# Token lists kept in SBUF and built with one-hot matmuls, one shared x1 buffer in DRAM with declared independence, and a rewritten block table in the Mamba + MoE kernel

A Trainium2 kernel in Tile, reviewed for correctness before it was run.

## The reference

~~~python
import numpy as np
import jax
import jax.numpy as jnp
def _softmax(x, axis=-1):
    return jax.nn.softmax(x, axis=axis)
def _gelu(x):
    return jax.nn.gelu(x, approximate=True)
def _silu(x):
    return jax.nn.silu(x)
def _sigmoid(x):
    return jax.nn.sigmoid(x)
def _layernorm(x, axis=-1, eps=1e-05):
    m = jnp.mean(x, axis=axis, keepdims=True)
    v = jnp.var(x, axis=axis, keepdims=True)
    return (x - m) / jnp.sqrt(v + eps)
def _scatter_add(tgt, idx, src, axis=0):
    return tgt.at[idx].add(src)
def _segment_sum(src, seg, n):
    return jax.ops.segment_sum(src, seg, n)
kernel_name = 'mk_seq_postln_d1_jaxref_r4_a0e41a'
def setup_inputs(seed: int=0):
    np.random.seed(seed)
    _w = jnp.asarray
    def _L0_attn_setup():
        import jax, jax.numpy as jnp
        import numpy as np
        D_MODEL, D_STATE, D_CONV, EXPAND = (256, 16, 4, 2)
        D_INNER = EXPAND * D_MODEL
        BATCH, SEQ = (2, 1024)
        key = jax.random.key(seed)
        ks = jax.random.split(key, 6)
        s = 0.02
        return {'input_tensor': jax.random.normal(ks[0], (BATCH, SEQ, D_MODEL), jnp.float32), 'W_in': jax.random.normal(ks[1], (D_MODEL, 2 * D_INNER), jnp.float32) * s, 'conv_w': jax.random.normal(ks[2], (D_INNER, 1, D_CONV), jnp.float32) * s, 'conv_b': jnp.zeros((D_INNER,), jnp.float32), 'W_x': jax.random.normal(ks[3], (D_INNER, 2 * D_STATE + 1), jnp.float32) * s, 'A_log': jnp.log(jnp.arange(1, D_STATE + 1, dtype=jnp.float32)), 'D_param': jnp.ones((D_INNER,), jnp.float32), 'W_out': jax.random.normal(ks[4], (D_INNER, D_MODEL), jnp.float32) * s}
    _L0_attn_in = _L0_attn_setup()
    def _L0_ffn_setup():
        import jax, jax.numpy as jnp
        import numpy as np
        D_MODEL, D_FF, N_EXP = (256, 1024, 8)
        key = jax.random.key(seed)
        ks = jax.random.split(key, 8)
        s = lambda fan_in: 1.0 / np.sqrt(fan_in)
        x = jax.random.normal(ks[0], (4, 512, D_MODEL), dtype=jnp.float32)
        Wr = jax.random.uniform(ks[1], (N_EXP, D_MODEL), jnp.float32, -s(D_MODEL), s(D_MODEL))
        br = jax.random.uniform(ks[2], (N_EXP,), jnp.float32, -s(D_MODEL), s(D_MODEL))
        W1 = jax.random.uniform(ks[3], (N_EXP, D_FF, D_MODEL), jnp.float32, -s(D_MODEL), s(D_MODEL))
        b1 = jax.random.uniform(ks[4], (N_EXP, D_FF), jnp.float32, -s(D_MODEL), s(D_MODEL))
        W2 = jax.random.uniform(ks[5], (N_EXP, D_MODEL, D_FF), jnp.float32, -s(D_FF), s(D_FF))
        b2 = jax.random.uniform(ks[6], (N_EXP, D_MODEL), jnp.float32, -s(D_FF), s(D_FF))
        return {'x': x, 'Wr': Wr, 'br': br, 'W1': W1, 'b1': b1, 'W2': W2, 'b2': b2}
    _L0_ffn_in = _L0_ffn_setup()
    _d = {'L0_attn_input_tensor': _L0_attn_in['input_tensor'], 'L0_attn_W_in': _L0_attn_in['W_in'], 'L0_attn_conv_w': _L0_attn_in['conv_w'], 'L0_attn_conv_b': _L0_attn_in['conv_b'], 'L0_attn_W_x': _L0_attn_in['W_x'], 'L0_attn_A_log': _L0_attn_in['A_log'], 'L0_attn_D_param': _L0_attn_in['D_param'], 'L0_attn_W_out': _L0_attn_in['W_out'], 'L0_ffn_Wr': _L0_ffn_in['Wr'], 'L0_ffn_br': _L0_ffn_in['br'], 'L0_ffn_W1': _L0_ffn_in['W1'], 'L0_ffn_b1': _L0_ffn_in['b1'], 'L0_ffn_W2': _L0_ffn_in['W2'], 'L0_ffn_b2': _L0_ffn_in['b2']}
    _x0 = _d['L0_attn_input_tensor']
    _d['L0_attn_input_tensor'] = jax.random.normal(jax.random.fold_in(jax.random.key(seed), 1), (1, 4096, 256), dtype=_x0.dtype)
    del _x0
    return _d
def reference(L0_attn_input_tensor, L0_attn_W_in, L0_attn_conv_w, L0_attn_conv_b, L0_attn_W_x, L0_attn_A_log, L0_attn_D_param, L0_attn_W_out, L0_ffn_Wr, L0_ffn_br, L0_ffn_W1, L0_ffn_b1, L0_ffn_W2, L0_ffn_b2):
    def _L0_attn_ref(input_tensor, W_in, conv_w, conv_b, W_x, A_log, D_param, W_out):
        import jax, jax.numpy as jnp
        import numpy as np
        D_MODEL, D_STATE, D_CONV, EXPAND = (256, 16, 4, 2)
        D_INNER = EXPAND * D_MODEL
        BATCH, SEQ = (2, 1024)
        b, seq, _ = input_tensor.shape
        n = D_STATE
        xz = input_tensor @ W_in
        conv_in, gated = (xz[..., :D_INNER], xz[..., D_INNER:])
        y = jax.lax.conv_general_dilated(conv_in.transpose(0, 2, 1), conv_w, window_strides=(1,), padding=[(D_CONV - 1, 0)], dimension_numbers=('NCH', 'OIH', 'NCH'), feature_group_count=D_INNER) + conv_b[None, :, None]
        convolved = jax.nn.silu(y.transpose(0, 2, 1))
        x_dbl = convolved @ W_x
        delta = jax.nn.softplus(x_dbl[..., :1])
        Bm = x_dbl[..., 1:1 + n]
        Cm = x_dbl[..., 1 + n:]
        A = -jnp.exp(A_log)
        deltaA = jnp.exp(delta * A)
        deltaBx = delta * Bm * convolved[..., :n]
        def step(h, inp):
            dA, dBx, c = inp
            h = dA * h + dBx
            return (h, jnp.sum(h * c, axis=-1))
        h0 = jnp.zeros((b, n), convolved.dtype)
        _, ys = jax.lax.scan(step, h0, (deltaA.transpose(1, 0, 2), deltaBx.transpose(1, 0, 2), Cm.transpose(1, 0, 2)))
        ssm_out = ys.T[:, :, None]
        skip_out = ssm_out + convolved * D_param
        gated_out = skip_out * jax.nn.silu(gated)
        return gated_out @ W_out
    def _L0_ffn_ref(x, Wr, br, W1, b1, W2, b2):
        import jax, jax.numpy as jnp
        import numpy as np
        D_MODEL, D_FF, N_EXP = (256, 1024, 8)
        B, S, D = x.shape
        xf = x.reshape(-1, D)
        logits = xf @ Wr.T + br
        expert_idx = jnp.argmax(logits, axis=-1)
        h = jax.nn.relu(jnp.einsum('td,efd->etf', xf, W1) + b1[:, None, :])
        y = jnp.einsum('etf,edf->etd', h, W2) + b2[:, None, :]
        out = y[expert_idx, jnp.arange(xf.shape[0])]
        return out.reshape(B, S, D)
    x = L0_attn_input_tensor
    x = _layernorm(x + _L0_attn_ref(x, L0_attn_W_in, L0_attn_conv_w, L0_attn_conv_b, L0_attn_W_x, L0_attn_A_log, L0_attn_D_param, L0_attn_W_out), axis=-1)
    x = _layernorm(x + _L0_ffn_ref(x, L0_ffn_Wr, L0_ffn_br, L0_ffn_W1, L0_ffn_b1, L0_ffn_W2, L0_ffn_b2), axis=-1)
    return x
_drawn_inputs = setup_inputs
def setup_inputs(seed=0):
    import zlib
    import numpy as np
    out = dict(_drawn_inputs(seed))
    spreads = {'L0_attn_conv_b': (0.0, 0.354), 'L0_attn_D_param': (1.0, 0.6)}
    factors = {'L0_attn_W_in': 3.15,
     'L0_attn_conv_w': 8.0,
     'L0_attn_W_x': 8.0,
     'L0_attn_A_log': 8.0,
     'L0_attn_W_out': 2.937,
     'L0_ffn_b1': 4.035,
     'L0_ffn_b2': 3.17}
    for name, (base, spread) in spreads.items():
        noise = np.random.default_rng([zlib.crc32(name.encode()), seed]).standard_normal(out[name].shape)
        drawn = base * np.exp(spread * noise) if base else spread * noise
        out[name] = jnp.asarray(drawn.astype(out[name].dtype))
    for name, factor in factors.items():
        out[name] = (out[name] * factor).astype(out[name].dtype)
    return out
~~~

## The kernel before

This version passed the check below.

~~~python
from contextlib import ExitStack
import concourse.bass as bass
import concourse.tile as tile
from concourse import mybir
from concourse._compat import with_exitstack
from concourse.masks import make_identity
F32 = mybir.dt.float32
I32 = mybir.dt.int32
BF16 = mybir.dt.bfloat16
AF = mybir.ActivationFunctionType
ALU = mybir.AluOpType
AX = mybir.AxisListType
PSUM = bass.MemoryType.PSUM
DRAM = bass.MemoryType.DRAM
P = 128
T, D = 4096, 256
DI, NS, KC = 512, 16, 4
NE, FF = 8, 1024
TB = 512
NB = T // TB
JT = TB // P
NT = T // P
DC = D // P
CC = DI // P
FC = FF // P
NSB = (T + NE * (P - 1)) // P
EARLY = {n: -(-(n * TB - NE * (P - 1)) // P) for n in (4, 6)}
AHEAD = 2
EPS = 1e-5
XW = 2 * NS + 1
O2 = DC * FF
OB = O2 + FC * D
OC = OB + FC
WROW = OC + D
RD, RB, RC = 0, 32, 64
NR = RC + NS
LOG_TERMS = 7
@with_exitstack
def mamba_moe(
    ctx: ExitStack,
    tc: tile.TileContext,
    x: bass.AP,
    xT: bass.AP,
    W_in: bass.AP,
    conv_w: bass.AP,
    conv_b: bass.AP,
    W_x: bass.AP,
    A_log: bass.AP,
    D_param: bass.AP,
    W_out: bass.AP,
    WrT: bass.AP,
    br: bass.AP,
    experts: bass.AP,
    out: bass.AP,
):
    nc = tc.nc
    const = ctx.enter_context(tc.tile_pool(name="const", bufs=1))
    dram = ctx.enter_context(tc.tile_pool(name="dram", bufs=1, space=DRAM))
    ps = ctx.enter_context(tc.tile_pool(name="ps", bufs=3, space=PSUM))
    def bank(tag, name, bufs=None):
        return ps.tile([P, 512], F32, tag=tag, name=name, bufs=bufs)
    x1d = dram.tile([T, D], F32, name="x1d")
    x1e = {n: dram.tile([n * TB, D], F32, name=f"x1e{n}") for n in EARLY}
    lists = dram.tile([NE * T, 1], F32, name="lists")
    win = const.tile([P, DC, 2 * DI], F32, name="win")
    for dc in range(DC):
        nc.sync.dma_start(win[:, dc, :], W_in[dc * P : (dc + 1) * P, :])
    cw = const.tile([P, CC, KC], F32, name="cw")
    nc.scalar.dma_start(cw, conv_w.rearrange("(c p) k -> p c k", p=P))
    cb = const.tile([P, CC], F32, name="cb")
    nc.scalar.dma_start(cb, conv_b)
    dp = const.tile([P, CC], F32, name="dp")
    nc.scalar.dma_start(dp, D_param)
    wx = const.tile([P, CC, XW], F32, name="wx")
    nc.scalar.dma_start(wx, W_x.rearrange("(c p) n -> p c n", p=P))
    al = const.tile([NS, 1], F32, name="al")
    nc.scalar.dma_start(al, A_log)
    wout = const.tile([P, CC, D], F32, name="wout")
    nc.scalar.dma_start(wout, W_out.rearrange("(c p) d -> p c d", p=P))
    wr = const.tile([P, DC, NE], F32, name="wr")
    nc.scalar.dma_start(wr, WrT.rearrange("(c p) e -> p c e", p=P))
    brb = const.tile([P, NE], F32, name="brb")
    nc.scalar.dma_start(brb, br.to_broadcast([P, NE]))
    ident = const.tile([P, P], F32, name="ident")
    make_identity(nc, ident)
    ones = const.tile([P, P], F32, name="ones")
    nc.gpsimd.memset(ones, 1.0)
    nega = const.tile([NS, 1], F32, name="nega")
    nc.scalar.activation(nega, al, AF.Exp)
    nc.vector.tensor_scalar(nega, nega, -1.0, None, ALU.mult)
    def iota(shape, pattern, base, channel, name):
        t = const.tile(shape, F32, name=name)
        nc.gpsimd.iota(
            t, pattern=pattern, base=base, channel_multiplier=channel,
            allow_small_or_imprecise_dtypes=True,
        )
        return t
    back = iota([P, NE], [[-1, NE]], NE, 0, "back")
    region = iota([P, NE], [[T, NE]], 0, 0, "region")
    part = iota([P, 1], [[0, 1]], 0, 1, "part")
    tok = iota([P, NT], [[P, NT]], 0, 1, "tok")
    first = iota([P, 1], [[0, 1]], 0, P, "first")
    free = const.tile([P, NE * T // P], F32, name="free")
    nc.gpsimd.memset(free, float(T))
    nc.scalar.dma_start(lists.rearrange("(p k) one -> p (k one)", p=P), free)
    tri = const.tile([P, P], F32, name="tri")
    nc.gpsimd.affine_select(
        tri, ones, pattern=[[1, P]], compare_op=ALU.is_gt, fill=0.0, base=0,
        channel_multiplier=-1,
    )
    trib = const.tile([P, P], BF16, name="trib")
    nc.vector.tensor_copy(trib, tri)
    oneb = const.tile([P, P], BF16, name="oneb")
    nc.vector.tensor_copy(oneb, ones)
    ones8 = const.tile([P, NE], F32, name="ones8")
    nc.gpsimd.memset(ones8, 1.0)
    earlier = const.tile([P, NT + 1, NE], BF16, name="earlier")
    nc.gpsimd.memset(earlier, 0.0)
    def layernorm(pool, rows, n, done, name):
        mv = pool.tile([P, n, 2], F32, tag="mv", name=f"mv{name}")
        for j in range(n):
            st = pool.tile([P, 6], F32, tag="st", name=f"st{name}_{j}")
            nc.vector.bn_stats(st, rows[:, j, :])
            nc.vector.bn_aggr(mv[:, j, :], st)
        sd = pool.tile([P, n], F32, tag="sd", name=f"sd{name}")
        nc.vector.tensor_scalar(sd, mv[:, :, 1], EPS, None, ALU.add)
        nc.scalar.activation(sd, sd, AF.Sqrt)
        nc.vector.reciprocal(sd, sd)
        for j in range(n):
            nc.vector.tensor_scalar(
                done[:, j, :], rows[:, j, :], mv[:, j, 0:1], sd[:, j : j + 1],
                ALU.subtract, ALU.mult,
            )
    index = {}
    taken = const.tile([P, NE], F32, name="taken")
    nc.gpsimd.memset(taken, 0.0)
    r1 = ctx.enter_context(tc.tile_pool(name="r1", bufs=1))
    def table(b0, nb, columns, source, final):
        def small(tag, shape, dtype=F32):
            return r1.tile([P, *shape], dtype, tag=tag, name=f"{tag}{b0}")
        widx = const.tile([P, nb], I32, name=f"widx{b0}")
        gidx = const.tile([P, nb], I32, name=f"gidx{b0}")
        sidx = const.tile([P, nb], I32, name=f"sidx{b0}")
        for b in range(nb):
            index[b0 + b] = source, *(t[:, b : b + 1] for t in (widx, gidx, sidx))
        pn = bank("tr", f"pn{b0}", 2)
        nc.tensor.matmul(
            pn[:, 0:NE], lhsT=oneb, rhs=earlier[:, columns, :], start=True, stop=True
        )
        up = small("up", [NE], I32)
        nc.vector.tensor_scalar(
            up, pn[:, 0:NE], float(P - 1) if final else 0.0, None, ALU.add
        )
        nc.vector.tensor_scalar(up, up, -P, None, ALU.bitwise_and)
        whole = small("whole", [NE])
        nc.vector.tensor_tensor(whole, up, taken, ALU.subtract)
        ends = small("ends", [NE])
        nc.vector.tensor_tensor_scan(ends, ones8, whole, 0.0, ALU.mult, ALU.add)
        starts = small("starts", [NE])
        nc.vector.tensor_tensor(starts, ends, whole, ALU.subtract)
        shift = small("shift", [NE])
        nc.vector.tensor_tensor(shift, region, starts, ALU.subtract)
        nc.vector.tensor_tensor(shift, shift, taken, ALU.add)
        full = ends[:, NE - 1 : NE]
        at = small("at", [1])
        nc.vector.scalar_tensor_tensor(at, full, -float(P), first, ALU.add, ALU.min)
        past = small("past", [NE])
        nc.vector.tensor_scalar(past, ends, at, None, ALU.is_le)
        here = small("here", [NE])
        nc.vector.scalar_tensor_tensor(here, starts, at, past, ALU.is_le, ALU.subtract)
        nc.vector.tensor_tensor(here, here, shift, ALU.mult)
        row = small("row", [1])
        nc.vector.tensor_reduce(row, here, AX.X, ALU.add)
        nc.vector.tensor_scalar(row, row, at, 1.0 / P, ALU.add, ALU.mult)
        rowi = small("rowi", [1], I32)
        nc.vector.tensor_copy(rowi, row)
        ids = small("ids", [P])
        nc.gpsimd.indirect_dma_start(
            out=ids[0:nb, :], out_offset=None,
            in_=lists.rearrange("(r p) one -> r (p one)", p=P),
            in_offset=bass.IndirectOffsetOnAxis(ap=rowi[0:nb, :], axis=0),
        )
        eb = small("eb", [1])
        nc.vector.tensor_reduce(eb, past, AX.X, ALU.add)
        ebw = small("ebw", [P])
        nc.vector.tensor_copy(ebw, eb.to_broadcast([P, P]))
        pe = bank("tr", f"pb{b0}", 2)
        nc.tensor.transpose(pe[:, 0:P], ebw, ident)
        wrow = small("wrow", [nb])
        nc.vector.tensor_scalar(wrow, pe[:, 0:nb], float(P), part, ALU.mult, ALU.add)
        nc.vector.tensor_copy(widx, wrow)
        if final:
            over = small("over", [1])
            nc.vector.tensor_scalar(over, first, full, float(T), ALU.is_ge, ALU.mult)
            nc.vector.tensor_scalar(ids[0:nb, :], ids[0:nb, :], over[0:nb, :], None, ALU.max)
        else:
            left = small("left", [NE])
            nc.vector.tensor_scalar(left, starts, -1.0, float(nb * P), ALU.mult, ALU.add)
            nc.vector.scalar_tensor_tensor(left, left, 0.0, whole, ALU.max, ALU.min)
            nc.vector.tensor_tensor(taken, taken, left, ALU.add)
        pi = bank("tr", f"pi{b0}", 2)
        nc.tensor.transpose(pi[:, 0:nb], ids[0:nb, :], ident[0:nb, 0:nb])
        nc.vector.tensor_copy(sidx, pi[:, 0:nb])
        idc = small("idc", [nb])
        nc.vector.tensor_scalar(idc, pi[:, 0:nb], float(T - 1), None, ALU.min)
        nc.vector.tensor_copy(gidx, idc)
    m2 = ctx.enter_context(tc.tile_pool(name="m2", bufs=2))
    m3 = ctx.enter_context(tc.tile_pool(name="m3", bufs=3))
    def fetch(b):
        xg = m3.tile([P, D], F32, tag="xg", name=f"xg{b}", bufs=4)
        nc.gpsimd.indirect_dma_start(
            out=xg, out_offset=None, in_=index[b][0],
            in_offset=bass.IndirectOffsetOnAxis(ap=index[b][2], axis=0),
        )
        we = m3.tile([P, WROW], F32, tag="we", name=f"we{b}")
        nc.gpsimd.indirect_dma_start(
            out=we, out_offset=None, in_=experts,
            in_offset=bass.IndirectOffsetOnAxis(ap=index[b][1], axis=0),
        )
        return xg, we
    def hidden(b, xg, we):
        px = bank("tr", f"pg{b}", 2)
        for dc in range(DC):
            nc.tensor.transpose(
                px[:, dc * P : (dc + 1) * P], xg[:, dc * P : (dc + 1) * P], ident
            )
        xgT = m2.tile([P, DC * P], F32, tag="xgT", name=f"xgT{b}")
        nc.vector.tensor_copy(xgT, px[:, 0 : DC * P])
        hT = m2.tile([P, FC, P], F32, tag="hT", name=f"hT{b}")
        for half in range(2):
            ph = bank("mm", f"ph{b}_{half}")
            fcs = range(half * FC // 2, (half + 1) * FC // 2)
            for n, fc in enumerate(fcs):
                for dc in range(DC):
                    at = dc * FF + fc * P
                    nc.tensor.matmul(
                        ph[:, n * P : (n + 1) * P], lhsT=we[:, at : at + P],
                        rhs=xgT[:, dc * P : (dc + 1) * P],
                        start=(dc == 0), stop=(dc == DC - 1),
                    )
            for n, fc in enumerate(fcs):
                bias = we[:, OB + fc : OB + fc + 1]
                if half == 0:
                    nc.scalar.activation(hT[:, fc, :], ph[:, n * P : (n + 1) * P], AF.Relu, bias=bias)
                else:
                    nc.vector.tensor_scalar(
                        hT[:, fc, :], ph[:, n * P : (n + 1) * P], bias, 0.0, ALU.add, ALU.max
                    )
        return hT
    def close(b, xg, we, hT):
        xs = m2.tile([P, D], F32, tag="xs", name=f"xs{b}")
        nc.vector.tensor_tensor(xs, xg, we[:, OC : OC + D], ALU.add)
        py = bank("o", f"pe{b}")
        for fc in range(FC):
            at = O2 + fc * D
            nc.tensor.matmul(
                py[:, 0:D], lhsT=hT[:, fc, :], rhs=we[:, at : at + D],
                start=(fc == 0), stop=(fc == FC - 1),
            )
        r = m2.tile([P, 1, D], F32, tag="r", name=f"r{b}")
        nc.vector.tensor_tensor(r[:, 0, :], py[:, 0:D], xs, ALU.add)
        y = m3.tile([P, 1, D], F32, tag="y", name=f"y{b}")
        layernorm(m2, r, 1, y, f"m{b}")
        nc.gpsimd.indirect_dma_start(
            out=out, out_offset=bass.IndirectOffsetOnAxis(ap=index[b][3], axis=0),
            in_=y[:, 0, :], in_offset=None, bounds_check=T - 1, oob_is_err=False,
        )
    fetched, hid = {}, {}
    def prefetch(b):
        for ahead in range(b, min(b + AHEAD, NSB - 1) + 1):
            if ahead in index and ahead not in fetched:
                fetched[ahead] = fetch(ahead)
    def step(b):
        prefetch(b)
        if b < NSB:
            hid[b] = hidden(b, *fetched[b])
        if b >= 1:
            close(b - 1, *fetched[b - 1], hid.pop(b - 1))
    with tc.tile_pool(name="a2", bufs=2) as a2, tc.tile_pool(name="a3", bufs=3) as a3:
        def project(i, before):
            xTb = a2.tile([P, DC, TB], F32, tag="xTb", name=f"xTb{i}")
            nc.sync.dma_start(
                xTb, xT[:, i * TB : (i + 1) * TB].rearrange("(c p) t -> p c t", p=P)
            )
            xc = a2.tile([P, CC, KC - 1 + TB], F32, tag="xc", name=f"xc{i}")
            cv = a3.tile([P, CC, TB], F32, tag="cv", name=f"cv{i}")
            sg = a3.tile([P, CC, TB], F32, tag="sg", name=f"sg{i}")
            if before is None:
                nc.gpsimd.memset(xc[:, :, 0 : KC - 1], 0.0)
            else:
                nc.gpsimd.tensor_copy(xc[:, :, 0 : KC - 1], before[:, :, TB : TB + KC - 1])
            for c in range(2 * CC):
                pm = bank("mm", f"pm{i}_{c}")
                for dc in range(DC):
                    nc.tensor.matmul(
                        pm, lhsT=win[:, dc, c * P : (c + 1) * P], rhs=xTb[:, dc, :],
                        start=(dc == 0), stop=(dc == DC - 1),
                    )
                if c >= CC:
                    nc.scalar.activation(sg[:, c - CC, :], pm, AF.Silu)
                    continue
                nc.scalar.copy(xc[:, c, KC - 1 :], pm)
                acc = a3.tile([P, TB], F32, tag="acc", name=f"acc{i}_{c}")
                nc.vector.tensor_scalar(
                    acc, xc[:, c, KC - 1 :], cw[:, c, KC - 1 : KC], cb[:, c : c + 1],
                    ALU.mult, ALU.add,
                )
                for k in range(KC - 1):
                    nc.vector.scalar_tensor_tensor(
                        acc, xc[:, c, k : k + TB], cw[:, c, k : k + 1], acc, ALU.mult, ALU.add
                    )
                nc.scalar.activation(cv[:, c, :], acc, AF.Silu)
            return xc, cv, sg
        def scan(i, cv, hbefore):
            xb = a2.tile([P, JT, D], F32, tag="xb", name=f"xb{i}")
            nc.sync.dma_start(
                xb, x[i * TB : (i + 1) * TB, :].rearrange("(j p) d -> p j d", p=P)
            )
            px = bank("tr", f"px{i}", 2)
            pxv = px[:, 0 : JT * XW].rearrange("p (j n) -> p j n", n=XW)
            for j in range(JT):
                for c in range(CC):
                    nc.tensor.matmul(
                        pxv[:, j, :], lhsT=cv[:, c, j * P : (j + 1) * P], rhs=wx[:, c, :],
                        start=(c == 0), stop=(c == CC - 1),
                    )
            xd = a2.tile([P, JT, XW], F32, tag="xd", name=f"xd{i}")
            nc.scalar.copy(xd, pxv)
            x0 = a2.tile([P, JT], F32, tag="x0", name=f"x0{i}")
            nc.vector.tensor_copy(x0, xd[:, :, 0])
            e = a2.tile([P, JT], F32, tag="e", name=f"e{i}")
            nc.vector.scalar_tensor_tensor(e, x0, -1.0, x0, ALU.mult, ALU.min)
            nc.scalar.activation(e, e, AF.Exp)
            s = a2.tile([P, JT], F32, tag="s", name=f"s{i}")
            nc.vector.tensor_scalar(s, e, 2.0, None, ALU.add)
            nc.vector.reciprocal(s, s)
            nc.vector.tensor_tensor(s, s, e, ALU.mult)
            w = a2.tile([P, JT], F32, tag="w", name=f"w{i}")
            nc.vector.tensor_tensor(w, s, s, ALU.mult)
            q = a2.tile([P, JT], F32, tag="q", name=f"q{i}")
            nc.vector.tensor_scalar(q, w, 1.0 / (2 * LOG_TERMS + 1), None, ALU.mult)
            for k in range(LOG_TERMS - 1, 0, -1):
                nc.vector.scalar_tensor_tensor(q, q, 1.0 / (2 * k + 1), w, ALU.add, ALU.mult)
            nc.vector.scalar_tensor_tensor(q, q, 1.0, s, ALU.add, ALU.mult)
            nc.vector.tensor_scalar(x0, x0, 0.0, None, ALU.max)
            delta = a2.tile([P, JT], F32, tag="delta", name=f"delta{i}")
            nc.vector.scalar_tensor_tensor(delta, q, 2.0, x0, ALU.mult, ALU.add)
            sr = a2.tile([P, JT, NR], F32, tag="sr", name=f"sr{i}")
            nc.gpsimd.memset(sr, 0.0)
            dwide = delta.unsqueeze(2).to_broadcast([P, JT, NS])
            nc.vector.tensor_copy(sr[:, :, RD : RD + NS], dwide)
            nc.vector.tensor_tensor(sr[:, :, RB : RB + NS], xd[:, :, 1 : 1 + NS], dwide, ALU.mult)
            nc.vector.tensor_copy(sr[:, :, RC : RC + NS], xd[:, :, 1 + NS : XW])
            pt = bank("tr", f"pt{i}", 2)
            for j in range(JT):
                nc.tensor.transpose(pt[0:NR, j * P : (j + 1) * P], sr[:, j, :], ident)
            dA = a2.tile([NS, TB], F32, tag="dA", name=f"dA{i}", bufs=1)
            nc.scalar.activation(dA, pt[RD : RD + NS, :], AF.Exp, scale=nega)
            dBx = a2.tile([NS, TB], F32, tag="dBx", name=f"dBx{i}", bufs=1)
            nc.vector.tensor_tensor(dBx, pt[RB : RB + NS, :], cv[0:NS, 0, :], ALU.mult)
            h = a2.tile([NS, TB], F32, tag="h", name=f"h{i}")
            nc.vector.tensor_tensor_scan(
                h, dA, dBx, 0.0 if hbefore is None else hbefore[:, TB - 1 : TB],
                ALU.mult, ALU.add,
            )
            hC = a2.tile([NS, TB], F32, tag="hC", name=f"hC{i}")
            nc.vector.tensor_tensor(hC, pt[RC : RC + NS, :], h, ALU.mult)
            return xb, h, hC
        def finish(i, xb, cv, sg, hC):
            py = bank("o", f"py{i}")
            nc.tensor.matmul(py, lhsT=ones[0:NS, :], rhs=hC, start=True, stop=True)
            for c in range(CC):
                nc.vector.scalar_tensor_tensor(
                    cv[:, c, :], cv[:, c, :], dp[:, c : c + 1], py, ALU.mult, ALU.add
                )
                eng = nc.vector if c % 2 else nc.gpsimd
                eng.tensor_tensor(sg[:, c, :], cv[:, c, :], sg[:, c, :], ALU.mult)
            for jj in range(0, JT, 2):
                po = bank("o", f"po{i}_{jj}")
                for j in (jj, jj + 1):
                    for c in range(CC):
                        nc.tensor.matmul(
                            po[:, (j - jj) * D : (j - jj + 1) * D],
                            lhsT=sg[:, c, j * P : (j + 1) * P], rhs=wout[:, c, :],
                            start=(c == 0), stop=(c == CC - 1),
                        )
                nc.vector.tensor_tensor(
                    xb[:, jj : jj + 2, :], po.rearrange("p (j d) -> p j d", d=D),
                    xb[:, jj : jj + 2, :], ALU.add,
                )
            x1 = a2.tile([P, JT, D], F32, tag="x1", name=f"x1{i}")
            layernorm(a2, xb, JT, x1, f"a{i}")
            for to in (x1d, *(x1e[n] for n in EARLY if i < n)):
                nc.sync.dma_start(
                    to[i * TB : (i + 1) * TB, :].rearrange("(j p) d -> p j d", p=P), x1
                )
            return x1
        def choose(i, x1):
            x1T = a2.tile([P, DC, TB], F32, tag="x1T", name=f"x1T{i}", bufs=1)
            for dc in range(DC):
                px = bank("tr", f"pxT{i}_{dc}", 2)
                for j in range(JT):
                    nc.tensor.transpose(
                        px[:, j * P : (j + 1) * P], x1[:, j, dc * P : (dc + 1) * P], ident
                    )
                nc.scalar.copy(x1T[:, dc, :], px)
            pl = bank("tr", f"pl{i}", 2)
            plv = pl[:, 0 : JT * NE].rearrange("p (j e) -> p j e", e=NE)
            for j in range(JT):
                for dc in range(DC):
                    nc.tensor.matmul(
                        plv[:, j, :], lhsT=x1T[:, dc, j * P : (j + 1) * P], rhs=wr[:, dc, :],
                        start=(dc == 0), stop=(dc == DC - 1),
                    )
            lg = a2.tile([P, JT, NE], F32, tag="lg", name=f"lg{i}")
            nc.vector.tensor_tensor(
                lg, plv, brb.unsqueeze(1).to_broadcast([P, JT, NE]), ALU.add
            )
            return lg
        def place(i, lg):
            best = a2.tile([P, JT], F32, tag="best", name=f"best{i}")
            nc.vector.tensor_reduce(best, lg, AX.X, ALU.max)
            nc.vector.tensor_tensor(
                lg, lg, best.unsqueeze(2).to_broadcast([P, JT, NE]), ALU.is_equal
            )
            backw = back.unsqueeze(1).to_broadcast([P, JT, NE])
            nc.vector.tensor_tensor(lg, lg, backw, ALU.mult)
            nc.vector.tensor_reduce(best, lg, AX.X, ALU.max)
            oh = a2.tile([P, JT, NE], BF16, tag="oh", name=f"oh{i}")
            nc.vector.tensor_tensor(
                oh, backw, best.unsqueeze(2).to_broadcast([P, JT, NE]), ALU.is_equal
            )
            for j in range(JT):
                at = i * JT + j
                nc.vector.tensor_tensor(
                    earlier[:, at + 1, :], earlier[:, at, :], oh[:, j, :], ALU.add
                )
            pr = bank("tr", f"pr{i}", 2)
            prv = pr[:, 0 : JT * NE]
            nc.tensor.matmul(
                prv, lhsT=trib, rhs=oh.rearrange("p j e -> p (j e)"), start=True, stop=False
            )
            nc.tensor.matmul(
                prv, lhsT=oneb,
                rhs=earlier[:, i * JT : (i + 1) * JT, :].rearrange("p j e -> p (j e)"),
                start=False, stop=True,
            )
            rk = a2.tile([P, JT, NE], F32, tag="rk", name=f"rk{i}")
            nc.vector.tensor_tensor(
                rk, prv.rearrange("p (j e) -> p j e", e=NE),
                region.unsqueeze(1).to_broadcast([P, JT, NE]), ALU.add,
            )
            nc.vector.tensor_tensor(rk, rk, oh, ALU.mult)
            nc.vector.tensor_reduce(best, rk, AX.X, ALU.add)
            at = a2.tile([P, JT], I32, tag="at", name=f"at{i}")
            nc.vector.tensor_copy(at, best)
            for j in range(JT):
                put = nc.gpsimd.indirect_dma_start(
                    out=lists,
                    out_offset=bass.IndirectOffsetOnAxis(ap=at[:, j : j + 1], axis=0),
                    in_=tok[:, i * JT + j : i * JT + j + 1], in_offset=None,
                )
                tc.declare_no_dep(put.ins, group="puts", reason="places are distinct")
                tc.add_to_no_dep_group("puts", put.ins)
        made, scanned = {}, {}
        def project_(i):
            made[i] = project(i, made[i - 1][0] if i else None)
        def scan_(i):
            scanned[i] = scan(i, made[i][1], scanned[i - 1][1] if i else None)
        def finish_(i):
            _, cv, sg = made[i]
            xb, _, hC = scanned[i]
            return finish(i, xb, cv, sg, hC)
        def place_(i, x1):
            place(i, choose(i, x1))
            done = len(index)
            if i + 1 in EARLY:
                table(done, EARLY[i + 1] - done, (i + 1) * JT, x1e[i + 1], final=False)
                if not done:
                    prefetch(0)
            if i == NB - 1:
                table(done, NSB - done, NT, x1d, final=True)
        for i in range(NB):
            project_(i)
            if i >= 1:
                scan_(i - 1)
            if i >= 2:
                place_(i - 2, finish_(i - 2))
        step(0)
        scan_(NB - 1)
        step(1)
        x1 = finish_(NB - 2)
        step(2)
        place_(NB - 2, x1)
        step(3)
        x1 = finish_(NB - 1)
        step(4)
        place_(NB - 1, x1)
    for b in range(5, NSB + 1):
        step(b)
def kernel(**inputs):
    import concourse.bacc as bacc
    import numpy as np
    from concourse.bass_utils import run_bass_kernel_spmd
    def given(name):
        return np.asarray(inputs[name])
    x = given("L0_attn_input_tensor").reshape(T, D)
    w1 = given("L0_ffn_W1").reshape(NE, FF, DC, P).transpose(0, 3, 2, 1).reshape(NE * P, DC * FF)
    w2 = given("L0_ffn_W2").reshape(NE, D, FC, P).transpose(0, 3, 2, 1).reshape(NE * P, FC * D)
    b1 = given("L0_ffn_b1").reshape(NE, FC, P).transpose(0, 2, 1).reshape(NE * P, FC)
    b2 = np.broadcast_to(given("L0_ffn_b2")[:, None, :], (NE, P, D)).reshape(NE * P, D)
    arrays = {
        "x": x,
        "xT": x.T,
        "W_in": given("L0_attn_W_in"),
        "conv_w": given("L0_attn_conv_w").reshape(DI, KC),
        "conv_b": given("L0_attn_conv_b").reshape(CC, P).T,
        "W_x": given("L0_attn_W_x"),
        "A_log": given("L0_attn_A_log").reshape(NS, 1),
        "D_param": given("L0_attn_D_param").reshape(CC, P).T,
        "W_out": given("L0_attn_W_out"),
        "WrT": given("L0_ffn_Wr").T,
        "br": given("L0_ffn_br").reshape(1, NE),
        "experts": np.concatenate([w1, w2, b1, b2], axis=1),
    }
    arrays = {f"in_{k}": np.ascontiguousarray(v) for k, v in arrays.items()}
    nc = bacc.Bacc("TRN2", target_bir_lowering=False, num_devices=1)
    args = [
        nc.dram_tensor(k, v.shape, mybir.dt.from_np(v.dtype), kind="ExternalInput").ap()
        for k, v in arrays.items()
    ]
    args.append(nc.dram_tensor("out_0", (T, D), F32, kind="ExternalOutput").ap())
    with tile.TileContext(nc) as tc:
        mamba_moe(tc, *args)
    r = run_bass_kernel_spmd(nc, [arrays], core_ids=[0])
    return r.results[0]["out_0"].reshape(1, T, D)
~~~

## The change

The change removes the DRAM round trip of the routing lists. Each token's place is split into a list row and a column, two one-hot fp16 matrices are multiplied on the PE, and the product is added into an SBUF tile `lists`. The block table is then computed for all blocks at once along the free axis, and a matmul with a one-hot `pick` reads out the token ids. The per-stage copies `x1e` give way to one `x1d` with a zero row for empty places, and no-dep groups let early gathers overlap the writes of later rows.

~~~diff
--- before.py
+++ after.py
@@ -6,8 +6,9 @@
 from concourse.masks import make_identity
 F32 = mybir.dt.float32
 I32 = mybir.dt.int32
 BF16 = mybir.dt.bfloat16
+F16 = mybir.dt.float16
 AF = mybir.ActivationFunctionType
 ALU = mybir.AluOpType
 AX = mybir.AxisListType
 PSUM = bass.MemoryType.PSUM
@@ -26,8 +27,9 @@
 NSB = (T + NE * (P - 1)) // P
 EARLY = {n: -(-(n * TB - NE * (P - 1)) // P) for n in (4, 6)}
 AHEAD = 2
 EPS = 1e-5
+OFF = 2 * NE * T
 XW = 2 * NS + 1
 O2 = DC * FF
 OB = O2 + FC * D
 OC = OB + FC
@@ -58,11 +60,9 @@
     dram = ctx.enter_context(tc.tile_pool(name="dram", bufs=1, space=DRAM))
     ps = ctx.enter_context(tc.tile_pool(name="ps", bufs=3, space=PSUM))
     def bank(tag, name, bufs=None):
         return ps.tile([P, 512], F32, tag=tag, name=name, bufs=bufs)
-    x1d = dram.tile([T, D], F32, name="x1d")
-    x1e = {n: dram.tile([n * TB, D], F32, name=f"x1e{n}") for n in EARLY}
-    lists = dram.tile([NE * T, 1], F32, name="lists")
+    x1d = dram.tile([T + 1, D], F32, name="x1d")
     win = const.tile([P, DC, 2 * DI], F32, name="win")
     for dc in range(DC):
         nc.sync.dma_start(win[:, dc, :], W_in[dc * P : (dc + 1) * P, :])
     cw = const.tile([P, CC, KC], F32, name="cw")
@@ -87,23 +87,35 @@
     nc.gpsimd.memset(ones, 1.0)
     nega = const.tile([NS, 1], F32, name="nega")
     nc.scalar.activation(nega, al, AF.Exp)
     nc.vector.tensor_scalar(nega, nega, -1.0, None, ALU.mult)
-    def iota(shape, pattern, base, channel, name):
-        t = const.tile(shape, F32, name=name)
+    def iota(shape, pattern, base, channel, name, dtype=F32):
+        t = const.tile(shape, dtype, name=name)
         nc.gpsimd.iota(
             t, pattern=pattern, base=base, channel_multiplier=channel,
             allow_small_or_imprecise_dtypes=True,
         )
         return t
     back = iota([P, NE], [[-1, NE]], NE, 0, "back")
     region = iota([P, NE], [[T, NE]], 0, 0, "region")
     part = iota([P, 1], [[0, 1]], 0, 1, "part")
-    tok = iota([P, NT], [[P, NT]], 0, 1, "tok")
-    first = iota([P, 1], [[0, 1]], 0, P, "first")
-    free = const.tile([P, NE * T // P], F32, name="free")
-    nc.gpsimd.memset(free, float(T))
-    nc.scalar.dma_start(lists.rearrange("(p k) one -> p (k one)", p=P), free)
+    LH = NE * T // P // P
+    lrow = iota([P, LH * P], [[P, LH * P]], 0, 0, "lrow", BF16)
+    lcol = iota([P, P], [[1, P]], 0, 0, "lcol")
+    prow = iota([P, LH], [[P * P, LH]], 0, P, "prow")
+    blockno = iota([P, NSB], [[P, NSB]], 0, 0, "blockno")
+    blockoff = iota([P, NSB], [[P, NSB]], OFF, 0, "blockoff")
+    code = const.tile([P, NT], F32, name="code")
+    for base, at in ((1, 0), (-T // 2, NT // 2)):
+        nc.gpsimd.iota(
+            code[:, at : at + NT // 2], pattern=[[P, NT // 2]], base=base, channel_multiplier=1,
+            allow_small_or_imprecise_dtypes=True,
+        )
+    lists = const.tile([P, LH * P], F32, name="lists")
+    nc.gpsimd.memset(lists, 0.0)
+    zero = const.tile([1, D], F32, name="zero")
+    nc.gpsimd.memset(zero, 0.0)
+    nc.scalar.dma_start(x1d[T : T + 1, :], zero)
     tri = const.tile([P, P], F32, name="tri")
     nc.gpsimd.affine_select(
         tri, ones, pattern=[[1, P]], compare_op=ALU.is_gt, fill=0.0, base=0,
         channel_multiplier=-1,
@@ -134,23 +146,20 @@
     index = {}
     taken = const.tile([P, NE], F32, name="taken")
     nc.gpsimd.memset(taken, 0.0)
     r1 = ctx.enter_context(tc.tile_pool(name="r1", bufs=1))
-    def table(b0, nb, columns, source, final):
+    def table(b0, nb, columns, early):
         def small(tag, shape, dtype=F32):
             return r1.tile([P, *shape], dtype, tag=tag, name=f"{tag}{b0}")
-        widx = const.tile([P, nb], I32, name=f"widx{b0}")
-        gidx = const.tile([P, nb], I32, name=f"gidx{b0}")
-        sidx = const.tile([P, nb], I32, name=f"sidx{b0}")
-        for b in range(nb):
-            index[b0 + b] = source, *(t[:, b : b + 1] for t in (widx, gidx, sidx))
+        def wide(a):
+            return a.unsqueeze(1).to_broadcast([P, nb, NE])
         pn = bank("tr", f"pn{b0}", 2)
         nc.tensor.matmul(
             pn[:, 0:NE], lhsT=oneb, rhs=earlier[:, columns, :], start=True, stop=True
         )
         up = small("up", [NE], I32)
         nc.vector.tensor_scalar(
-            up, pn[:, 0:NE], float(P - 1) if final else 0.0, None, ALU.add
+            up, pn[:, 0:NE], 0.0 if early else float(P - 1), None, ALU.add
         )
         nc.vector.tensor_scalar(up, up, -P, None, ALU.bitwise_and)
         whole = small("whole", [NE])
         nc.vector.tensor_tensor(whole, up, taken, ALU.subtract)
@@ -158,61 +167,57 @@
         nc.vector.tensor_tensor_scan(ends, ones8, whole, 0.0, ALU.mult, ALU.add)
         starts = small("starts", [NE])
         nc.vector.tensor_tensor(starts, ends, whole, ALU.subtract)
         shift = small("shift", [NE])
-        nc.vector.tensor_tensor(shift, region, starts, ALU.subtract)
+        nc.vector.scalar_tensor_tensor(shift, region, -float(OFF), starts, ALU.add, ALU.subtract)
         nc.vector.tensor_tensor(shift, shift, taken, ALU.add)
-        full = ends[:, NE - 1 : NE]
-        at = small("at", [1])
-        nc.vector.scalar_tensor_tensor(at, full, -float(P), first, ALU.add, ALU.min)
-        past = small("past", [NE])
-        nc.vector.tensor_scalar(past, ends, at, None, ALU.is_le)
-        here = small("here", [NE])
-        nc.vector.scalar_tensor_tensor(here, starts, at, past, ALU.is_le, ALU.subtract)
-        nc.vector.tensor_tensor(here, here, shift, ALU.mult)
-        row = small("row", [1])
+        number = blockno[:, 0:nb].unsqueeze(2).to_broadcast([P, nb, NE])
+        past = small("past", [nb, NE])
+        nc.vector.tensor_tensor(past, wide(ends), number, ALU.is_le)
+        here = small("here", [nb, NE])
+        nc.vector.tensor_tensor(here, wide(starts), number, ALU.is_le)
+        nc.vector.tensor_tensor(here, here, past, ALU.subtract)
+        nc.vector.tensor_tensor(here, here, wide(shift), ALU.mult)
+        row = small("row", [nb])
         nc.vector.tensor_reduce(row, here, AX.X, ALU.add)
-        nc.vector.tensor_scalar(row, row, at, 1.0 / P, ALU.add, ALU.mult)
-        rowi = small("rowi", [1], I32)
-        nc.vector.tensor_copy(rowi, row)
-        ids = small("ids", [P])
-        nc.gpsimd.indirect_dma_start(
-            out=ids[0:nb, :], out_offset=None,
-            in_=lists.rearrange("(r p) one -> r (p one)", p=P),
-            in_offset=bass.IndirectOffsetOnAxis(ap=rowi[0:nb, :], axis=0),
-        )
-        eb = small("eb", [1])
+        nc.vector.tensor_tensor(row, row, blockoff[:, 0:nb], ALU.add)
+        pick = small("pick", [LH, nb])
+        for h in range(LH):
+            nc.vector.tensor_scalar(pick[:, h, :], row, prow[:, h : h + 1], None, ALU.is_equal)
+        pi = bank("tr", f"pi{b0}", 2)
+        for h in range(LH):
+            nc.tensor.matmul(
+                pi[:, 0:nb], lhsT=lists[:, h * P : (h + 1) * P], rhs=pick[:, h, :],
+                start=(h == 0), stop=(h == LH - 1),
+            )
+        eb = small("eb", [nb])
         nc.vector.tensor_reduce(eb, past, AX.X, ALU.add)
-        ebw = small("ebw", [P])
-        nc.vector.tensor_copy(ebw, eb.to_broadcast([P, P]))
-        pe = bank("tr", f"pb{b0}", 2)
-        nc.tensor.transpose(pe[:, 0:P], ebw, ident)
-        wrow = small("wrow", [nb])
-        nc.vector.tensor_scalar(wrow, pe[:, 0:nb], float(P), part, ALU.mult, ALU.add)
-        nc.vector.tensor_copy(widx, wrow)
-        if final:
-            over = small("over", [1])
-            nc.vector.tensor_scalar(over, first, full, float(T), ALU.is_ge, ALU.mult)
-            nc.vector.tensor_scalar(ids[0:nb, :], ids[0:nb, :], over[0:nb, :], None, ALU.max)
-        else:
+        nc.vector.tensor_scalar(eb, eb, float(NE - 1), float(P), ALU.min, ALU.mult)
+        widx = const.tile([P, nb], I32, name=f"widx{b0}")
+        nc.vector.tensor_scalar(widx, eb, part, None, ALU.add)
+        half = small("half", [nb])
+        nc.vector.tensor_scalar(half, pi[:, 0:nb], 0.0, -float(T + 1), ALU.is_gt, ALU.mult)
+        tidx = const.tile([P, nb], I32, name=f"tidx{b0}")
+        nc.vector.scalar_tensor_tensor(tidx, pi[:, 0:nb], float(T), half, ALU.add, ALU.add)
+        for b in range(nb):
+            index[b0 + b] = early, widx[:, b : b + 1], tidx[:, b : b + 1]
+        if early:
             left = small("left", [NE])
             nc.vector.tensor_scalar(left, starts, -1.0, float(nb * P), ALU.mult, ALU.add)
             nc.vector.scalar_tensor_tensor(left, left, 0.0, whole, ALU.max, ALU.min)
             nc.vector.tensor_tensor(taken, taken, left, ALU.add)
-        pi = bank("tr", f"pi{b0}", 2)
-        nc.tensor.transpose(pi[:, 0:nb], ids[0:nb, :], ident[0:nb, 0:nb])
-        nc.vector.tensor_copy(sidx, pi[:, 0:nb])
-        idc = small("idc", [nb])
-        nc.vector.tensor_scalar(idc, pi[:, 0:nb], float(T - 1), None, ALU.min)
-        nc.vector.tensor_copy(gidx, idc)
     m2 = ctx.enter_context(tc.tile_pool(name="m2", bufs=2))
     m3 = ctx.enter_context(tc.tile_pool(name="m3", bufs=3))
     def fetch(b):
         xg = m3.tile([P, D], F32, tag="xg", name=f"xg{b}", bufs=4)
-        nc.gpsimd.indirect_dma_start(
-            out=xg, out_offset=None, in_=index[b][0],
+        rows = nc.gpsimd.indirect_dma_start(
+            out=xg, out_offset=None, in_=x1d,
             in_offset=bass.IndirectOffsetOnAxis(ap=index[b][2], axis=0),
         )
+        early = index[b][0]
+        if early:
+            tc.declare_no_dep(rows.ins, group=f"after{early}", reason="later rows")
+            tc.add_to_no_dep_group(f"rows{early}", rows.ins)
         we = m3.tile([P, WROW], F32, tag="we", name=f"we{b}")
         nc.gpsimd.indirect_dma_start(
             out=we, out_offset=None, in_=experts,
             in_offset=bass.IndirectOffsetOnAxis(ap=index[b][1], axis=0),
@@ -261,9 +266,9 @@
         nc.vector.tensor_tensor(r[:, 0, :], py[:, 0:D], xs, ALU.add)
         y = m3.tile([P, 1, D], F32, tag="y", name=f"y{b}")
         layernorm(m2, r, 1, y, f"m{b}")
         nc.gpsimd.indirect_dma_start(
-            out=out, out_offset=bass.IndirectOffsetOnAxis(ap=index[b][3], axis=0),
+            out=out, out_offset=bass.IndirectOffsetOnAxis(ap=index[b][2], axis=0),
             in_=y[:, 0, :], in_offset=None, bounds_check=T - 1, oob_is_err=False,
         )
     fetched, hid = {}, {}
     def prefetch(b):
@@ -387,14 +392,17 @@
                 nc.vector.tensor_tensor(
                     xb[:, jj : jj + 2, :], po.rearrange("p (j d) -> p j d", d=D),
                     xb[:, jj : jj + 2, :], ALU.add,
                 )
-            x1 = a2.tile([P, JT, D], F32, tag="x1", name=f"x1{i}")
+            x1 = a2.tile([P, JT, D], F32, tag="x1", name=f"x1{i}", bufs=1)
             layernorm(a2, xb, JT, x1, f"a{i}")
-            for to in (x1d, *(x1e[n] for n in EARLY if i < n)):
-                nc.sync.dma_start(
-                    to[i * TB : (i + 1) * TB, :].rearrange("(j p) d -> p j d", p=P), x1
-                )
+            put = nc.sync.dma_start(
+                x1d[i * TB : (i + 1) * TB, :].rearrange("(j p) d -> p j d", p=P), x1
+            )
+            for n in EARLY:
+                if i >= n:
+                    tc.declare_no_dep(put.ins, group=f"rows{n}", reason="later rows")
+                    tc.add_to_no_dep_group(f"after{n}", put.ins)
             return x1
         def choose(i, x1):
             x1T = a2.tile([P, DC, TB], F32, tag="x1T", name=f"x1T{i}", bufs=1)
             for dc in range(DC):
@@ -453,16 +461,32 @@
             nc.vector.tensor_tensor(rk, rk, oh, ALU.mult)
             nc.vector.tensor_reduce(best, rk, AX.X, ALU.add)
             at = a2.tile([P, JT], I32, tag="at", name=f"at{i}")
             nc.vector.tensor_copy(at, best)
+            coli = a2.tile([P, JT], I32, tag="coli", name=f"coli{i}")
+            nc.vector.tensor_scalar(coli, at, P - 1, None, ALU.bitwise_and)
+            row = a2.tile([P, JT], F32, tag="row", name=f"row{i}")
+            nc.vector.tensor_tensor(row, best, coli, ALU.subtract)
+            col = a2.tile([P, JT], F32, tag="col", name=f"col{i}")
+            nc.vector.tensor_copy(col, coli)
+            rowh = a2.tile([P, JT, LH * P], F16, tag="rowh", name=f"rowh{i}", bufs=1)
+            colh = a2.tile([P, JT, P], F16, tag="colh", name=f"colh{i}", bufs=1)
             for j in range(JT):
-                put = nc.gpsimd.indirect_dma_start(
-                    out=lists,
-                    out_offset=bass.IndirectOffsetOnAxis(ap=at[:, j : j + 1], axis=0),
-                    in_=tok[:, i * JT + j : i * JT + j + 1], in_offset=None,
+                nc.gpsimd.tensor_scalar(
+                    rowh[:, j, :], lrow, row[:, j : j + 1],
+                    code[:, i * JT + j : i * JT + j + 1], ALU.is_equal, ALU.mult,
                 )
-                tc.declare_no_dep(put.ins, group="puts", reason="places are distinct")
-                tc.add_to_no_dep_group("puts", put.ins)
+                nc.vector.tensor_scalar(
+                    colh[:, j, :], lcol, col[:, j : j + 1], None, ALU.is_equal
+                )
+            pz = bank("tr", f"pz{i}", 2)
+            for h in range(LH):
+                for j in range(JT):
+                    nc.tensor.matmul(
+                        pz[:, h * P : (h + 1) * P], lhsT=rowh[:, j, h * P : (h + 1) * P],
+                        rhs=colh[:, j, :], start=(j == 0), stop=(j == JT - 1),
+                    )
+            nc.vector.tensor_tensor(lists, lists, pz[:, 0 : LH * P], ALU.add)
         made, scanned = {}, {}
         def project_(i):
             made[i] = project(i, made[i - 1][0] if i else None)
         def scan_(i):
@@ -474,19 +498,19 @@
         def place_(i, x1):
             place(i, choose(i, x1))
             done = len(index)
             if i + 1 in EARLY:
-                table(done, EARLY[i + 1] - done, (i + 1) * JT, x1e[i + 1], final=False)
-                if not done:
-                    prefetch(0)
-            if i == NB - 1:
-                table(done, NSB - done, NT, x1d, final=True)
+                table(done, EARLY[i + 1] - done, (i + 1) * JT, early=i + 1)
+            elif i == NB - 1:
+                table(done, NSB - done, NT, early=None)
         for i in range(NB):
             project_(i)
             if i >= 1:
                 scan_(i - 1)
             if i >= 2:
                 place_(i - 2, finish_(i - 2))
+            if 0 in index:
+                prefetch(0)
         step(0)
         scan_(NB - 1)
         step(1)
         x1 = finish_(NB - 2)
@@ -494,10 +518,11 @@
         place_(NB - 2, x1)
         step(3)
         x1 = finish_(NB - 1)
         step(4)
+        step(5)
         place_(NB - 1, x1)
-    for b in range(5, NSB + 1):
+    for b in range(6, NSB + 1):
         step(b)
 def kernel(**inputs):
     import concourse.bacc as bacc
     import numpy as np
~~~

## The check

The check is the build for the chip, then a run in the instruction-level simulator with its race detector on. The run must end, and the outputs must be finite and agree with the reference within bounds. The ways it can end:

A. it passes
B. a data race: two accesses to the same memory (SBUF, PSUM or DRAM) that nothing orders, a PSUM bank conflict among them
C. a semaphore race: a wait that different increments can meet, or an increment or clear that is not ordered with a wait and can change what the wait sees
D. deadlock or hang: instructions wait on each other for ever, whether the build finds the cycle, the simulator stops, or the run times out
E. NaN or inf turns up in an output or on the way
F. wrong values: finite, but they differ from the reference by more than the check allows
G. a read of memory that was never written or still holds another tile's data, or an access out of bounds
H. the build refuses the kernel: no space, an operand or instruction that the hardware rules do not allow, or a check of the builder such as low-precision accumulation
I. the chip stops the program with an error

## The review, before the run

**x1d, the place that deserves the least trust.** Writers are eight `put` DMAs on the sync queue and one zero-row DMA from the scalar queue. Readers are the gpsimd gathers `in_=x1d`, whose static range is the whole tensor.
- Early blocks skip ordering against later puts through the groups `rows{n}` and `after{n}`.
- Fetch 0 is traced before put 4, so put 4 finds it in `rows4`. Fetch 3 is traced after put 4, so it finds put 4 in `after4`. Both directions are covered.
- Stage 6 gathers stay ordered behind puts 4 and 5, because only `i >= n` enters `after6`. The zero row is in no group.
- Puts write disjoint rows, so no put hides an earlier one in the access history. Final fetches declare nothing and wait for all puts.
- The claim is true only if early blocks hold no later token. Whole blocks at n=4 number at least (2048−1016)/128 = 8.06, so 9. At n=6 they number at least 17. Both equal `EARLY`, so every early slot is a token below n·512.
- A race detector that used the static range would still object. The old `lists` scatters were also mutually unordered over a whole-tensor range and passed, which suggests resolved addresses. All of those were on one queue, however, so the doubt is not fully closed.

**SBUF space.** Summing tags padded to 32 B gives about 211,040 B per partition before and 212,832 B after. The Trainium skill's "SBUF — State Buffer" page leaves about 208 KiB usable, which is 212,992 B. The margin is about 160 B. It exists only because `x1`, `rowh` and `colh` have `bufs=1`. This is the second risk.

**Single buffers and deadlock.** `x1{i}` is read by its put and by `choose(i)`, both traced before `finish(i+1)` writes it, in the loop and in the tail. `rowh` and `colh` are freed by the `pz` matmuls. `step(5)` needs blocks 5 to 7, and 17 blocks are indexed by then. The final loop starts at 6, so no step is skipped or repeated. The slot for `we` 7 waits on `close(4)`, which does not need `place_(NB - 1, x1)`. The repeated `prefetch(0)` is idempotent.

**PSUM.** The tags give tr 2 + mm 3 + o 3 = 8 banks. In `pz` the h=0 group finishes before the h=1 start flag. The skill's "PSUM — Partial Sum Buffer" page says that flag clears bits and not data, so the first half survives. `pi` accumulates over h in one group.

**Encoding.** `LH` is 2. `code` is 1..2048 for the first half and −2048..−1 for the second, all exact in fp16. `lrow` reaches 255·128, eight significant bits, exact in bf16. Places are distinct, so each cell of `pz` gets at most one nonzero product. Decoding gives v−1 for v>0, v+4096 for v<0 and 4096 for v=0, which is the zero row. The output scatter drops 4096 through `bounds_check=T - 1`.

**Table.** `here` is 1 only for starts ≤ 128b < ends, and empty experts cancel. The row is region + taken + 128b − starts, with ±65536 cancelling exactly in fp32. Past the end, the row is at least 65536 and matches no `prow` (at most 32640), so the id is T. `eb` is clamped to 7, so `widx` stays in range. `lhsT=lists[:, h*P...]` puts column n on partition n, as the gather index needs. The blocks needed are at most 39, equal to `NSB`.

**Operands.** The two pointer scalars of the gpsimd `tensor_scalar` are both fp32. `I32` outputs and mixed I32/F32 inputs have precedents in `up` and `whole`. The gpsimd `is_equal` from bf16 to fp16 is new and carries a small build risk.

**Uninitialised reads.** `lists` is zeroed, both halves of `code` are filled, and every gathered row has been written and waited for. Padding rows are zeros, and layernorm has `EPS`, so they stay finite.

A 69%, B 11%, C 1%, D 3%, E 1%, F 3%, G 2%, H 9%, I 1%

Forecast: A

## The result

The version passed the check.

## An earlier try

An earlier version of this change was refused by the build:

~~~text
ValueError: Not enough space for pool "a3" with 54 kb per partition, max_allocated=0 in MemoryType.SB. There was 46.5 kb per partition left
  Pool allocated at kernel.py:284
  line 559, in kernel: mamba_moe(tc, *args)
~~~

From that version to this one:

~~~diff
--- before.py
+++ after.py
@@ -88,8 +88,8 @@
     nega = const.tile([NS, 1], F32, name="nega")
     nc.scalar.activation(nega, al, AF.Exp)
     nc.vector.tensor_scalar(nega, nega, -1.0, None, ALU.mult)
-    def iota(shape, pattern, base, channel, name):
-        t = const.tile(shape, F32, name=name)
+    def iota(shape, pattern, base, channel, name, dtype=F32):
+        t = const.tile(shape, dtype, name=name)
         nc.gpsimd.iota(
             t, pattern=pattern, base=base, channel_multiplier=channel,
             allow_small_or_imprecise_dtypes=True,
@@ -99,7 +99,7 @@
     region = iota([P, NE], [[T, NE]], 0, 0, "region")
     part = iota([P, 1], [[0, 1]], 0, 1, "part")
     LH = NE * T // P // P
-    lrow = iota([P, LH * P], [[P, LH * P]], 0, 0, "lrow")
+    lrow = iota([P, LH * P], [[P, LH * P]], 0, 0, "lrow", BF16)
     lcol = iota([P, P], [[1, P]], 0, 0, "lcol")
     prow = iota([P, LH], [[P * P, LH]], 0, P, "prow")
     blockno = iota([P, NSB], [[P, NSB]], 0, 0, "blockno")
@@ -393,7 +393,7 @@
                     xb[:, jj : jj + 2, :], po.rearrange("p (j d) -> p j d", d=D),
                     xb[:, jj : jj + 2, :], ALU.add,
                 )
-            x1 = a2.tile([P, JT, D], F32, tag="x1", name=f"x1{i}")
+            x1 = a2.tile([P, JT, D], F32, tag="x1", name=f"x1{i}", bufs=1)
             layernorm(a2, xb, JT, x1, f"a{i}")
             put = nc.sync.dma_start(
                 x1d[i * TB : (i + 1) * TB, :].rearrange("(j p) d -> p j d", p=P), x1
@@ -468,8 +468,8 @@
             nc.vector.tensor_tensor(row, best, coli, ALU.subtract)
             col = a2.tile([P, JT], F32, tag="col", name=f"col{i}")
             nc.vector.tensor_copy(col, coli)
-            rowh = a2.tile([P, JT, LH * P], F16, tag="rowh", name=f"rowh{i}")
-            colh = a2.tile([P, JT, P], F16, tag="colh", name=f"colh{i}")
+            rowh = a2.tile([P, JT, LH * P], F16, tag="rowh", name=f"rowh{i}", bufs=1)
+            colh = a2.tile([P, JT, P], F16, tag="colh", name=f"colh{i}", bufs=1)
             for j in range(JT):
                 nc.gpsimd.tensor_scalar(
                     rowh[:, j, :], lrow, row[:, j : j + 1],
~~~

## Why

**SBUF space decides first, and the earlier try shows it.** Pool `a3` holds `cv`, `sg` and `acc` at three buffers each: 3 × (8192 + 8192 + 2048) = 55,296 B, the "54 kb" of the message. With "46.5 kb per partition left", the try was 7.5 kb short.

The four edits save 512 B (`lrow` in `BF16`), 4096 B (`x1` at `bufs=1`), 2048 B (`rowh`) and 1024 B (`colh`). That is 7680 B, or 7.5 kb. If the printed figure is exact, nothing is left over. The smallest saving is 512 B, so leaving any one edit out should have brought the refusal back (not run). The try stopped in allocation and says nothing about races or values.

**The single buffers do not close a cycle.** The readers of `x1{i}`, its put and the transposes in `choose(i)`, stand in code before `finish(i+1)`, the next writer, in the loop and in the tail. `rowh` and `colh` are read by the `pz` matmuls of their own `place`, before the next `place` writes them.

**The narrower `lrow` still compares exactly.** It holds multiples of 128 up to 255 · 128 = 32,640. That needs eight significant bits, which bf16 has. A list with row numbers above 256 would have rounded some, and the `ALU.is_equal` would have missed or matched the wrong row (not run).

**The shared `x1d` rests on a count.** Whole blocks number at least 9 after four token blocks and at least 17 after six, equal to `EARLY`, whatever the routing. Every early gather therefore names only tokens below n · 512. Puts are exempt only under `if i >= n:`, so puts 0 to n−1 still order before the gathers of stage n. Had the test been `i >= n - 1`, a gather could have met put n−1 with nothing ordering them (not run). Final gathers declare nothing and wait for every put.

**Empty places read a written row.** An empty cell of `lists` is 0 and decodes to `T`, and `nc.scalar.dma_start(x1d[T : T + 1, :], zero)` fills that row. Without it the gather would have read DRAM that was never written (not run). The scatter drops the row through `bounds_check=T - 1`.

**Token codes stay exact in fp16.** They run 1..2048 and −2048..−1. Plain numbers up to 4096 would have lost odd values above 2048 and sent some rows to the wrong token (not run).

**PSUM groups in `pz` do not interleave.** With `for h` outside `for j`, the first half is finished before the second half's `start`. The Trainium skill's "PSUM — Partial Sum Buffer" page says a starting matmul clears the accumulate bits of the whole bank, not its data. On the chip, with the loops swapped, the second matmul of the first half would have overwritten the product of the first instead of adding to it (not run).

**Not settled.** The pass does not show whether the race detector resolves gather addresses or accepts the declared groups. It does not show how the space message rounds. No run left out a single edit.

## On a chip

The simulator pass leaves open whether the float32 matmul of `lists` with `pick` returns token codes exactly on the chip; nothing shown settles it. Puts n and later may also overlap there with the gathers of stage n, with no wait between them: the skill's "DMA: Bandwidth & Descriptors" page gives no order without a completion semaphore, so safety rests on the row count in the code.

## The review in hindsight

The review forecast the pass correctly. The step that bore most on it was the count that whole blocks number at least `EARLY`, joined with reading both directions of the `rows{n}` and `after{n}` groups. It also named SBUF space as the second risk, and the earlier try confirms that this area was tight.

Its space paragraph has two weak points. It says the margin "exists only because `x1`, `rowh` and `colh` have `bufs=1`", but `lrow` in `BF16` saves 512 B, more than the 160 B it found, so that edit was needed too. The width of `lrow` is on the `iota` line and could have been added to the list.

The 160 B also assumed that all of 208 KiB is open to pools. The message, not available to the review, gives a shortfall equal to the savings, which suggests no margin unless the figure is rounded. Its doubt about a detector that uses static ranges was fairly left open; the pass shows that no report came, not why.

## What to carry to other kernels

When a change moves a list from DRAM into SBUF, sum every pool with its buffer counts, and check which narrowings and single buffers the total depends on. For each tile cut to one buffer, confirm that all its readers stand before the next writer in code. For each tile cut to a narrower dtype, write out the range of values and the most significant bits that any of them needs, which need not be those of the largest. Where accesses are declared independent, prove disjoint rows by a count that holds for any data, and check that the exemption starts at exactly that row.
